# A change to a kernel

A Trainium2 kernel in raw Bass. Each change is traced through the code before it is run; then its result is given, and at the end why.

## The inputs

From the reference program:

~~~python
kernel_name = 'mk_adaln_ffn_d2_seqx_r4_0c89f5'
~~~

The reference program's inputs, by name, type and shape:

~~~text
x: float32 [4, 512, 512]
fside_BxSxS_0: float32 [4, 512, 512]
cond_512: float32 [4, 128]
L0_cond_w: float32 [512]
L0_cond_u: float32 [512]
L0_ffn_gate_w: float32 [8, 512]
L0_ffn_router_bias: float32 [8]
L0_ffn_W1: float32 [8, 512, 352]
L0_ffn_W3: float32 [8, 512, 352]
L0_ffn_W2: float32 [8, 352, 512]
L0_ffn_sw1: float32 [704, 512]
L0_ffn_sw3: float32 [704, 512]
L0_ffn_sw2: float32 [512, 704]
L1_cond_w: float32 [512]
L1_cond_u: float32 [512]
L1_ffn_gate_w: float32 [14, 512]
L1_ffn_cls_w: float32 [14, 512]
L1_ffn_extra_scale: float32 [14]
L1_ffn_extra_bias: float32 [14]
L1_ffn_wg: float32 [14, 352, 512]
L1_ffn_wu: float32 [14, 352, 512]
L1_ffn_wd: float32 [14, 512, 352]
L1_ffn_sg: float32 [704, 512]
L1_ffn_su: float32 [704, 512]
L1_ffn_sd: float32 [512, 704]
~~~

## The kernel

This version passes the check below. Parts that the changes do not touch are left out, as marked.

~~~python
from contextlib import ExitStack
import numpy as np
import concourse.bass as bass
from concourse import mybir
P = 128
B, T, D = 4, 512, 512
N = B * T
NT = N // P
C = D // P
F = 352
FC = -(-F // P)
EXPERTS = (8, 14)
K = 2
SLOTS = tuple(N * K // P + e for e in EXPERTS)
UP = C * 2 * F
WC = UP + FC * D
PIECES = ((0, UP // 2), (UP // 2, UP), (UP, WC))
NP, UPP = len(PIECES), 2
UP_PIECES, DOWN_PIECES = range(UPP), range(UPP, NP)
EM, SM = max(EXPERTS), max(SLOTS)
LAYERS = len(EXPERTS)
NW = LAYERS * B * C
AHEAD_X = 4
E30 = float(np.float32(np.exp(np.float32(30.0))))
def build(nc, x, kt, cond, wdec, ub, gates, bias, scale1, wts, out):
    f32, i32, f32r = mybir.dt.float32, mybir.dt.int32, mybir.dt.float32r
    ALU, ACT, AX = mybir.AluOpType, mybir.ActivationFunctionType, mybir.AxisListType
    ds = bass.ds
    ctx = ExitStack()
    with ctx:
        def sb(name, shape, dt=f32):
            return ctx.enter_context(nc.sbuf_tensor(name, shape, dt))
        def ps(name):
            return ctx.enter_context(nc.psum_tensor(name, [P, 512], f32))
        def sem(name):
            return ctx.enter_context(nc.semaphore(name))
        base_d = nc.dram_tensor("base_d", [N + P, D], f32, kind="Internal").ap()
        x1_d = nc.dram_tensor("x1_d", [N + P, D], f32, kind="Internal").ap()
        acc_d = (x1_d, out)
        xacc = sb("xacc", [P, NT, D])
        ratio = sb("ratio", [P, B, C, T])
        raw = sb("raw", [P, WC])
# ... lines 43 to 45 left out
        before = sb("before", [P, P])
# ... lines 47 to 65 left out
        wl = sb("wl", [P, LAYERS, C])
        ul = sb("ul", [P, NW])
        dec = sb("dec", [P, LAYERS, B, C])
        osc = sb("osc", [P, LAYERS, B, C])
        tf = sb("tf", [P, B])
        dfac, sfac = sb("dfac", [P, B]), sb("sfac", [P, B])
        gw = [sb("gw0", [P, C, EXPERTS[0]]), sb("gw1", [P, C, 2 * EXPERTS[1]])]
        biasb = [sb(f"biasb{l}", [P, EXPERTS[l]]) for l in range(LAYERS)]
        scaleb = sb("scaleb", [P, EXPERTS[1]])
        iota_e = sb("iota_e", [P, EM])
        rows_j = sb("rows_j", [P, NT])
# ... lines 77 to 94 left out
        def in_slot(l):
            n = SLOTS[l]
            return flat_ratio[:, K * NT * P:K * NT * (P + 2 * n)].rearrange("p (k a s) -> p k a s", k=K * NT, a=2)
        slot_w = sb("slot_w", [P, SM])
        slot_f = sb("slot_f", [P, 2, SM])
        slot_i = sb("slot_i", [P, SM], i32)
        CHANGED, ORD, UPCODE, DOWNCODE, OTHER, BUF = range(6)
# ... lines 102 to 107 left out
        XT, GT, Y, LG = ps("XT"), ps("GT"), ps("Y"), ps("LG")
# ... lines 109 to 141 left out
        wkv = sem("wkv")
# ... lines 143 to 147 left out
        U = [0, 2 * NT + SLOTS[0]]
        X = [0, 2 * NT + SLOTS[0]]
        V = [0, NT + SLOTS[0]]
        W = [0, 3 * NP]
        def static_buffer(m):
            return WC if m // NP % 3 == 1 else 0
        PARTS = {0: (("fin", 1),), 1: (("x", 0),), 2: (("fin", 2),), 3: (("x", 1),), 4: (("fin", 3),),
                 5: (("x", 2),), 7: (("fin", 4), ("x", 3))}
        LAST = {0: (("fin", 1), ("fin", 2), ("fin", 3))}
        AHEAD = 5
        def parts(b, k):
            table = LAST if b == B - 1 else PARTS
            before_k = sum(len(table.get(i, ())) for i in range(k))
            return [(kind, j, b * 8 + (AHEAD + before_k + n)) for n, (kind, j) in enumerate(table.get(k, ()))]
        block = ctx.enter_context(nc.Block())
        @block.sync
        def _(sp):
            def load_w(l, e, p, loaded):
                lo, hi = PIECES[p]
                sp.dma_start(raw[:, lo:hi], wts[l][ds(e, 1), :, lo:hi].rearrange("e p n -> (e p) n")).then_inc(loaded[p], 16)
            def load_x(l, t):
                sp.dma_start(xacc[:, t, :], (x, x1_d)[l][t * P:(t + 1) * P, :]).then_inc(xacc_in[t], 16)
            def store_base(l, t, q):
                sp.wait_ge(xT_sb, q + (2 * NT * l + 1))
                sp.dma_start(base_d[t * P:(t + 1) * P, :], btok[t % 2][:, :]).then_inc(base_out[t % 2], 16)
            def store_acc(l, t):
                sp.wait_ge(y_added, NT * l + t + 2)
                sp.dma_start(acc_d[l][t * P:(t + 1) * P, :], xacc[:, t, :]).then_inc(acc_out, 16)
            def load_ahead(l, s, pieces):
                changed = sp.value_load(tab[0:1, CHANGED, ds(s, 1)])
                with sp.If(changed > 0):
                    o = sp.value_load(tab[0:1, ORD, ds(s, 1)], min_val=0, max_val=EM - 1)
                    e = sp.value_load(chosen[0:1, ds(o + 2, 1)], min_val=0, max_val=EXPERTS[l] - 1)
                    for p in pieces:
                        sp.wait_ge(ex_lo[l], o * NP + (p + 2))
                        load_w(l, e, p, ex_in[l])
            for l in range(LAYERS):
                E, NS = EXPERTS[l], SLOTS[l]
# ... lines 186 to 233 left out
                load_ahead(l, 0, UP_PIECES)
                with sp.Fori(0, NS - 1) as s:
                    load_ahead(l, s, DOWN_PIECES)
                    load_ahead(l, s + 1, UP_PIECES)
# ... lines 238 to 242 left out
        def _(pool):
# ... lines 244 to 253 left out
            def iota(dst, pattern, base=0, by_row=0):
                nc.gpsimd.iota(dst, pattern, base=base, channel_multiplier=by_row,
                               allow_small_or_imprecise_dtypes=True).then_inc(consts, 1)
# ... lines 257 to 262 left out
            iota(spare1[:, :], [[1, 1]], N + 1, 1)
            def clamp(n, par):
                pool.wait_ge(exp_k, n + 1)
                pool.sem_inc(pool_on, 1)
                nc.gpsimd.tensor_scalar(ek[par][:, :], ek[par][:, :], E30, None, ALU.min).then_inc(min_k, 1)
                pool.wait_ge(exp_u, n + 1)
                pool.sem_inc(pool_on, 1)
                nc.gpsimd.tensor_scalar(euk[par][:, :], euk[par][:, :], E30, None, ALU.min).then_inc(min_u, 1)
            def products(n, par, load=True):
                pool.wait_ge(min_k, n + 1)
                if not (isinstance(n, int) and n == 0):
                    pool.wait_ge(wkv, n)
                nc.gpsimd.tensor_tensor(ekv[:, :], ek[par][:, :], kb[par][:, :], ALU.mult).then_inc(kv, 1)
                pool.wait_ge(min_u, n + 1)
                nc.gpsimd.tensor_tensor(eukv[:, :], euk[par][:, :], kb[par][:, :], ALU.mult).then_inc(ukv, 1)
                if load:
                    pool.wait_ge(ukv, n + 1)
                    pool.wait_ge(kv, n + 1)
                    pool.dma_start(kb[par][:, :], kt[ds(n + 2, 1), :, :].rearrange("n p t -> (n p) t")).then_inc(k_in[par], 16)
            def add_den(n, par):
                pool.wait_ge(min_u, n + 1)
                pool.wait_ge(den_sum, n + 1)
                nc.gpsimd.tensor_tensor(rec[:, :], rec[:, :], euk[par][:, :], ALU.add).then_inc(den, 1)
            def add_num(n):
                pool.wait_ge(num_sum, n + 1)
                pool.wait_ge(ukv, n + 1)
                nc.gpsimd.tensor_tensor(fwd[:, :], fwd[:, :], eukv[:, :], ALU.add).then_inc(num, 1)
            def gather(l, s):
                if s < AHEAD_X:
                    pool.wait_ge(slots_known, l + 1)
                    pool.wait_ge(x_lo, V[l] + NT)
                    pool.wait_ge(xT_ps, X[l] + 2 * NT)
                    for par in range(2):
                        pool.wait_ge(base_out[par], 16 * (NT // 2) * (l + 1))
                else:
                    pool.wait_ge(xT_ps, X[l] + 2 * NT + s - AHEAD_X + 1)
                if l == 0 and s == 0:
                    pool.wait_ge(spare_zero, 48)
                nc.gpsimd.indirect_dma_start(xs[s % AHEAD_X], None, base_d[:, :],
                                             bass.IndirectOffsetOnAxis(ap=slot_i[:, s:s + 1], axis=0)).then_inc(xs_in[s % AHEAD_X], 16)
            def add_rows(l, s):
                pool.wait_ge(y_copied, l * SLOTS[0] + s + 1)
                if s == 0:
                    pool.wait_ge(acc_out, 16 * NT * (l + 1))
                if l or s:
                    pool.wait_ge(y_out, 16 * (l * SLOTS[0] + s))
                nc.gpsimd.indirect_dma_start(acc_d[l][:, :], bass.IndirectOffsetOnAxis(ap=slot_i[:, s:s + 1], axis=0),
                                             yb[s % 2][:, :], None, compute_op=ALU.add).then_inc(y_out, 16)
            clamp(0, 0)
            for n in range(NW // 2):
                products(n, n % 2)
                add_den(n, n % 2)
                add_num(n)
                clamp(n + 1, (n + 1) % 2)
            for l in range(LAYERS):
                NS = SLOTS[l]
                for s in range(AHEAD_X):
                    gather(l, s)
                for s in range(NS):
                    if s + AHEAD_X < NS:
                        gather(l, s + AHEAD_X)
                    if s:
                        add_rows(l, s - 1)
                    n = NW // 2 + (s - 2) // 2
                    if l == 0 and 2 <= s < 2 + NW:
                        if s % 2 == 0:
                            products(n, n % 2, load=n + 2 < NW)
                            add_den(n, n % 2)
                        else:
                            add_num(n)
                            if n + 1 < NW:
                                clamp(n + 1, (n + 1) % 2)
                add_rows(l, NS - 1)
            o = pool.value_load(tab[0:1, ORD, NS - 1:NS], min_val=0, max_val=EM - 1)
            for p in range(NP):
                pool.wait_ge(ex_in[LAYERS - 1][p], o * 16 + 32)
                pool.sem_inc(raw_landed, 1)
        @block.scalar
        def _(act):
            def exps(n, par):
                act.wait_ge(k_in[par], 16 * (n // 2 + 1) if isinstance(n, int) else n * 8 + (16 - 8 * par))
                if not (isinstance(n, int) and n < 2):
                    act.wait_ge(wkv, n - 1)
                nc.scalar.activation(ek[par][:, :], kb[par][:, :], ACT.Exp).then_inc(exp_k, 1)
                nc.scalar.activation(euk[par][:, :], kb[par][:, :], ACT.Exp, bias=ul[:, ds(n, 1)]).then_inc(exp_u, 1)
            def part(l, kind, t, j, q):
                if kind == "x":
                    act.wait_ge(xT_ps, q + (X[l] + 1))
                    if t >= 4:
                        act.wait_ge(x_lo, t + (V[l] - 3))
                    nc.scalar.activation(bT[j], XT[:, :], ACT.Tanh, scale=0.5).then_inc(xT_sb, 1)
                else:
                    act.wait_ge(xT_ps, q + (X[l] + 1))
                    par = j % 2
                    if t >= 2:
                        act.wait_ge(base_out[par], 16 * (l * NT // 2 + t // 2))
                    elif l:
                        act.wait_ge(y_out, 16 * SLOTS[0])
                    nc.scalar.activation(btok[par][:, :], XT[:, :], ACT.Copy).then_inc(xT_sb, 1)
            def split_tile(l, t, j):
                act.wait_ge(bT_sb, t + (NT * l + 1))
                if t >= 2:
                    act.wait_ge(h3_ps, t * 2 + (U[l] - 1))
                elif l:
                    act.wait_ge(h3_ps, U[l])
                nc.scalar.activation(xTh[j % 2][:, :], bT[j % 4], ACT.Copy).then_inc(x_hi, 1)
            def tanh(u, par):
                act.wait_ge(h1_ps, u + 1)
                nc.scalar.activation(g[par][:, 0:F], h1[par][:, 0:F], ACT.Tanh, scale=0.5).then_inc(tanh_sb, 1)
            def split_g(u):
                act.wait_ge(gT_ps, u + 1)
                nc.scalar.activation(gTh[:, :], GT[:, 0:FC * P], ACT.Copy).then_inc(gT_hi, 1)
            def split_slot(l, s, par):
                act.wait_ge(xT_ps, s + (X[l] + 2 * NT + 1))
                if isinstance(s, int) and s == 0:
                    act.wait_ge(h3_ps, U[l] + 2 * NT - 2)
                else:
                    act.wait_ge(h3_ps, s + (U[l] + 2 * NT - 1))
                nc.scalar.activation(xTh[par][:, :], XT[:, :], ACT.Copy).then_inc(x_hi, 1)
            def copy_y(l, s, par, first=False):
                act.wait_ge(unit_done, U[l] + 2 * NT + s + 1)
                if first:
                    act.wait_ge(base_out[par], 16 * (NT // 2) * (l + 1))
                    act.wait_ge(slots_known, l + 1)
                else:
                    act.wait_ge(y_out, 16 * l * SLOTS[0] + 16 * (s - 1))
                nc.scalar.activation(yb[par][:, :], Y[:, :], ACT.Copy, scale=slot_w[:, ds(s, 1)]).then_inc(y_copied, 1)
            def static_hi(m):
                p, (lo, hi), at = m % NP, PIECES[m % NP], static_buffer(m)
                act.wait_ge(dw_in[p], 16 * (m // NP + 1))
                nc.scalar.activation(w_hi[:, at + lo:at + hi], raw[:, lo:hi], ACT.Copy).then_inc(dw_hi, 1)
            def changed(s):
                return act.value_load(tab[0:1, CHANGED, ds(s, 1)])
            def split_w(l, s, pieces, is_changed):
                with act.If(is_changed > 0):
                    o = act.value_load(tab[0:1, ORD, ds(s, 1)], min_val=0, max_val=EM - 1)
                    at = act.value_load(tab[0:1, OTHER, ds(s, 1)], min_val=0, max_val=WC)
                    for p in pieces:
                        lo, hi = PIECES[p]
                        act.wait_ge(ex_in[l][p], o * 16 + 16)
                        act.sem_inc(act_on, 1)
                        nc.scalar.activation(w_hi[:, ds(at + lo, hi - lo)], raw[:, lo:hi], ACT.Copy).then_inc(ex_hi[l], 1)
            act.wait_ge(wkv_p_in, 48)
            nc.scalar.activation(wl[:, :, :], wl[:, :, :], ACT.Exp).then_inc(astep, 1)
# ... lines 407 to 410 left out
            for n in range(2):
                exps(n, n)
            for l in range(LAYERS):
                NS = SLOTS[l]
# ... lines 415 to 420 left out
                else:
                    for m in range(NP):
                        static_hi(m)
                    exps(2, 0)
                    for t in range(2):
                        part(l, "x", t, t, t)
                    for m in range(NP, 2 * NP - 1):
                        static_hi(m)
                    exps(3, 1)
                    for t in range(2, 4):
                        part(l, "x", t, t, t)
                    static_hi(2 * NP - 1)
                    exps(4, 0)
                split_tile(l, 0, 0)
                part(l, "fin", 0, 0, 4)
# ... lines 436 to 439 left out
                def batch(b):
                    for k in range(8):
                        u = b * 8 + (U[l] + k)
                        last = b == B - 1
                        todo = parts(b, k)
                        if k == 7 and not last:
                            split_tile(l, b * 4 + 4, 4)
                        split_g(u)
                        if k in (0, 2, 4):
                            split_tile(l, b * 4 + (1 + k // 2), 1 + k // 2)
                        if k == 7 and not last:
                            kind, j, q = todo[0]
                            part(l, kind, b * 4 + 4, j, q)
                        if not (last and k == 7):
                            tanh(u + 1, (k + 1) % 2)
                        for kind, j, q in (todo[1:] if k == 7 else todo):
                            part(l, kind, b * 4 + (j if kind == "fin" else 4 + j), j, q)
                        if l == 0 and k % 2 == 0 and not last:
                            exps(b * C + (C + k // 2 + 1), (k // 2 + 1) % 2)
                        if last and k == 0:
                            route(l)
                def route(l):
                    n = NT * EXPERTS[l]
                    act.wait_ge(rt_dve, 3 * l + 1)
                    if l == 0:
                        nc.scalar.activation(rB[:, 0:n], rA[:, 0:n], ACT.Tanh, scale=0.5).then_inc(rt_act, 1)
                    else:
                        nc.scalar.activation(rB[:, 0:n].rearrange("p (t e) -> p t e", t=NT),
                                             rA[:, 0:2 * n].rearrange("p (t e) -> p t e", t=NT)[:, :, EM:], ACT.Tanh, scale=0.5).then_inc(rt_act, 1)
                        act.wait_ge(rt_dve, 6)
                        nc.scalar.activation(rB[:, 0:n], rB[:, 0:n], ACT.Exp).then_inc(rt_act, 1)
                for b in range(B):
                    batch(b)
                act.wait_ge(unit_done, U[l] + 2 * NT - 1)
                for m in range(2 * NP, 3 * NP):
                    static_hi(W[l] + m)
                for s in range(2):
                    split_slot(l, s, s)
                u0 = U[l] + 2 * NT
                tanh(u0, 0)
                def slot(s, par, up=True, ahead=True, first=False):
                    here = changed(s)
                    if up:
                        next_one = changed(s + 1)
                    split_g(s + u0)
                    split_w(l, s, DOWN_PIECES, here)
                    if up:
                        tanh(s + (u0 + 1), 1 - par)
                        split_w(l, s + 1, UP_PIECES[:1], next_one)
                    if ahead:
                        split_slot(l, s + 2, par)
                    if up:
                        split_w(l, s + 1, UP_PIECES[1:], next_one)
                    copy_y(l, s, par, first)
                split_w(l, 0, UP_PIECES, changed(0))
                for s in range(2):
                    slot(s, s, first=True)
                if l == 0:
                    with act.Fori(0, NW // 4 - 1) as i:
                        for k in range(4):
                            slot(i * 4 + (2 + k), k % 2)
                            if k % 2 == 0:
                                exps(i * 2 + (NW // 2 + 1 + k // 2), (k // 2 + 1) % 2)
                    for k in range(4):
                        slot(2 + NW - 4 + k, k % 2)
                        if k == 0:
                            exps(NW - 1, 1)
                    done = 2 + NW
                else:
                    done = 2
                with act.Fori(done // 2, NS // 2 - 1) as i:
                    for k in range(2):
                        slot(i * 2 + k, k)
                slot(NS - 2, 0, ahead=False)
                slot(NS - 1, 1, up=False, ahead=False)
        @block.vector
        def _(dve):
            done = {"n": 0}
            def link(ins):
                done["n"] += 1
                ins.then_inc(step, 1)
                dve.wait_ge(step, done["at"] + done["n"])
            done["at"] = 0
            def enter(i, per_round):
                done["base"], done["outer"], done["n"] = done["n"], done["at"], 0
                done["at"] = i * per_round + done["base"]
            def leave(rounds, per_round):
                assert done["n"] == per_round, done["n"]
                done["at"], done["n"] = done["outer"], done["base"] + rounds * per_round
            flat_dec = dec[:, :, :, :].rearrange("p l b c -> p (l b c)")
            flat_osc = osc[:, :, :, :].rearrange("p l b c -> p (l b c)")
            WKV_LINKS = 5
            def wkv_part(n, par, q, part):
                dec_n, osc_n = flat_dec[:, ds(n, 1)], flat_osc[:, ds(n, 1)]
                if part in (1, 3):
                    src = ek[par] if part == 1 else ekv
                    if part == 1:
                        if not (isinstance(n, int) and n == 0):
                            dve.wait_ge(wkv, n)
                        dve.wait_ge(min_k, n + 1)
                    else:
                        dve.wait_ge(den_sum, n + 1)
                        dve.wait_ge(kv, n + 1)
                    nc.vector.tensor_tensor_scan(fwd[:, :], dec_n.to_broadcast([P, T]), src[:, :], 0.0, ALU.mult, ALU.add)
                    link(nc.vector.tensor_tensor_scan(bwd[:, 0:T][:, ::-1], dec_n.to_broadcast([P, T]),
                                                      src[:, ::-1], 0.0, ALU.mult, ALU.add))
                elif part == 2:
                    nc.vector.scalar_tensor_tensor(rec[:, :], bwd[:, 1:T + 1], dec_n, fwd[:, :], ALU.mult, ALU.add).then_inc(den_sum, 1)
                elif part == 4:
                    nc.vector.scalar_tensor_tensor(fwd[:, :], bwd[:, 1:T + 1], dec_n, fwd[:, :], ALU.mult, ALU.add).then_inc(num_sum, 1)
                elif part in (5, 6):
                    if part == 5:
                        dve.wait_ge(den, n + 1)
                        link(nc.vector.tensor_scalar(rec[:, :], rec[:, :], 1e-8, None, ALU.max))
                    half = slice((part - 5) * T // 2, (part - 4) * T // 2)
                    link(nc.vector.reciprocal(rec[:, half], rec[:, half]))
                else:
                    dve.wait_ge(num, n + 1)
                    nc.vector.scalar_tensor_tensor(flat_ratio[:, ds(q * T, T)], fwd[:, :], osc_n, rec[:, :],
                                                   ALU.mult, ALU.mult).then_inc(wkv, 1)
            def finish(l, t, b, j):
                dve.wait_ge(xT_sb, use_x(t, b, j) + (2 * NT * l + 1))
                if l == 0:
                    dve.wait_ge(wkv, b * C + C)
                else:
                    dve.wait_ge(wkv, NW)
                nc.vector.scalar_tensor_tensor(bT[j].rearrange("p (c t) -> p c t", c=C), bT[j].rearrange("p (c t) -> p c t", c=C), 1.0,
                                               ratio[:, ds(b, 1), :, j * P:(j + 1) * P].rearrange("p a c t -> p (a c) t"),
                                               ALU.add, ALU.mult).then_inc(bT_sb, 1)
            def use_x(t, b, j):
                if t < 4:
                    return t
                return (b - 1) * 8 + (AHEAD + (1, 3, 5, 7)[j])
            def split_tile(l, t, j):
                dve.wait_ge(x_hi, t + (V[l] + 1))
                nc.vector.tensor_tensor(xTl[j % 2][:, :], bT[j % 4], xTh[j % 2][:, :].bitcast(f32), ALU.subtract).then_inc(x_lo, 1)
            def split_slot(l, s, par):
                dve.wait_ge(x_hi, s + (V[l] + NT + 1))
                nc.vector.tensor_tensor(xTl[par][:, :], XT[:, :], xTh[par][:, :].bitcast(f32), ALU.subtract).then_inc(x_lo, 1)
            def split_g(u):
                dve.wait_ge(gT_hi, u + 1)
                nc.vector.tensor_tensor(gTl[:, :], GT[:, 0:FC * P], gTh[:, :].bitcast(f32), ALU.subtract).then_inc(gT_lo, 1)
            def static_lo(m):
                p, (lo, hi), at = m % NP, PIECES[m % NP], static_buffer(m)
                dve.wait_ge(dw_hi, m + 1)
                nc.vector.tensor_tensor(w_lo[:, at + lo:at + hi], raw[:, lo:hi],
                                        w_hi[:, at + lo:at + hi].bitcast(f32), ALU.subtract).then_inc(dw_lo, 1)
            def changed(s):
                return dve.value_load(tab[0:1, CHANGED, ds(s, 1)])
            def split_w(l, s, pieces, is_changed):
                with dve.If(is_changed > 0):
                    o = dve.value_load(tab[0:1, ORD, ds(s, 1)], min_val=0, max_val=EM - 1)
                    at = dve.value_load(tab[0:1, OTHER, ds(s, 1)], min_val=0, max_val=WC)
                    for p in pieces:
                        lo, hi = PIECES[p]
                        dve.wait_ge(ex_hi[l], o * NP + (p + 1))
                        nc.vector.tensor_tensor(w_lo[:, ds(at + lo, hi - lo)], raw[:, lo:hi],
                                                w_hi[:, ds(at + lo, hi - lo)].bitcast(f32), ALU.subtract).then_inc(ex_lo[l], 1)
            def gate(u, par):
                dve.wait_ge(tanh_sb, u + 1)
                link(nc.vector.scalar_tensor_tensor(g[par][:, 0:F], g[par][:, 0:F], 1.0, h1[par][:, 0:F], ALU.add, ALU.mult))
                dve.wait_ge(h3_ps, u + 1)
                nc.vector.scalar_tensor_tensor(g[par][:, 0:F], g[par][:, 0:F], 0.5, h3[par][:, 0:F], ALU.mult, ALU.mult).then_inc(g_sb, 1)
            def add_shared(l, t):
                dve.wait_ge(unit_done, U[l] + 2 * t + 2)
                dve.wait_ge(xacc_in[t], 16 * (l + 1))
                nc.vector.tensor_tensor(xacc[:, t, :], xacc[:, t, :], Y[:, :], ALU.add).then_inc(y_added, 1)
            v3 = lambda l, a: a[:, 0:NT * EXPERTS[l]].rearrange("p (t e) -> p t e", t=NT)
            wide = lambda l, a: a[:, :].rearrange("p (t a) -> p t a", a=1).to_broadcast([P, NT, EXPERTS[l]])
            row = lambda l, a: a[:, 0:EXPERTS[l]].rearrange("p (a e) -> p a e", a=1).to_broadcast([P, NT, EXPERTS[l]])
            def route_scores(l):
                E = EXPERTS[l]
                n = NT * E
                a3, b3, c3 = v3(l, rA), v3(l, rB), v3(l, rC)
                dve.wait_ge(logits, NT * (l + 1))
                if l == 0:
                    dve.wait_ge(spare_zero, 48)
                    nc.vector.tensor_copy(rA[:, 0:n], LG[:, 0:n]).then_inc(rt_dve, 1)
                    dve.wait_ge(rt_act, 1)
                    link(nc.vector.tensor_scalar(b3, b3, 0.5, 0.5, ALU.mult, ALU.add))
                    link(nc.vector.tensor_tensor(a3, b3, row(0, biasb[0]), ALU.add))
                else:
                    both3 = rA[:, 0:2 * n].rearrange("p (t e) -> p t e", t=NT)
                    nc.vector.tensor_copy(rA[:, 0:2 * n], LG[:, 0:2 * n]).then_inc(rt_dve, 1)
                    dve.wait_ge(rt_act, 2)
                    link(nc.vector.scalar_tensor_tensor(b3, b3, 1.0, both3[:, :, E:], ALU.add, ALU.mult))
                    link(nc.vector.scalar_tensor_tensor(b3, b3, 0.5, both3[:, :, 0:E], ALU.mult, ALU.mult))
                    link(nc.vector.scalar_tensor_tensor(rB[:, 0:n], rB[:, 0:n], -1.0, rB[:, 0:n], ALU.mult, ALU.max))
                    link(nc.vector.tensor_reduce(m16[0][:, :], b3, AX.X, ALU.max))
                    nc.vector.tensor_tensor(b3, b3, wide(1, m16[0]), ALU.subtract).then_inc(rt_dve, 2)
                    dve.wait_ge(rt_act, 3)
                    link(nc.vector.tensor_reduce(m16[0][:, :], b3, AX.X, ALU.add))
                    link(nc.vector.reciprocal(m16[1][:, :], m16[0][:, :]))
                    link(nc.vector.tensor_tensor(b3, b3, wide(1, m16[1]), ALU.mult))
                    link(nc.vector.tensor_tensor(a3, b3, row(1, biasb[1]), ALU.add))
                    link(nc.vector.tensor_tensor(c3, b3, row(1, scaleb), ALU.mult))
                    link(nc.vector.tensor_scalar(rB[:, 0:n], rC[:, 0:n], 1.0, None, ALU.add))
            def route_choose(l, j):
# ... lines 638 to 641 left out
                link(nc.vector.tensor_tensor(c3, c3, row(l, iota_e), ALU.add))
                link(nc.vector.tensor_reduce(m16[1][:, :], c3, AX.X, ALU.min))
                link(nc.vector.tensor_tensor(v3(l, oh[j]), row(l, iota_e), wide(l, m16[1]), ALU.is_equal))
                if j + 1 < K:
# ... lines 646 to 658 left out
            def place_tables(l):
                E, NS = EXPERTS[l], SLOTS[l]
# ... lines 661 to 671 left out
                link(nc.vector.tensor_tensor_scan(ends[:, 0:E], ones[:, 0:E], ntiles[:, 0:E], 0.0, ALU.mult, ALU.add))
                link(nc.vector.tensor_scalar(counts[:, 0:E], ntiles[:, 0:E], 1.0, None, ALU.min))
                link(nc.vector.tensor_tensor_scan(filled[:, 0:E], ones[:, 0:E], counts[:, 0:E], 0.0, ALU.mult, ALU.add))
                NO = EM + 2
                ro = rD[:, 0:NO * E].rearrange("p (s e) -> p s e", s=NO)
                link(nc.vector.tensor_tensor(ro, by_slot(NO), over(filled, NO), ALU.is_gt))
                link(nc.vector.tensor_reduce(rB[:, 0:NO], ro, AX.X, ALU.add))
                nc.vector.tensor_scalar(chosen[:, :], rB[:, 0:NO], float(E - 1), None, ALU.min)
                rs = rD[:, 0:NS * E].rearrange("p (s e) -> p s e", s=NS)
                link(nc.vector.tensor_tensor(rs, by_slot(NS), over(ends, NS), ALU.is_gt))
# ... lines 682 to 684 left out
                order, changed = tabf[:, ORD, 0:NS], tabf[:, CHANGED, 0:NS]
                link(nc.vector.tensor_scalar(order, rB[:, 0:NS], filled[:, E - 1:E], None, ALU.min))
                nc.vector.memset(tabf[:, CHANGED, 0:1], 0.0)
                link(nc.vector.tensor_tensor(tabf[:, CHANGED, 1:NS], tabf[:, ORD, 1:NS], tabf[:, ORD, 0:NS - 1], ALU.subtract))
# ... lines 689 to 700 left out
            def place_tokens(l):
                E = EXPERTS[l]
# ... lines 703 to 716 left out
            def each(a, n):
                return a[:, :].rearrange("p (k a) -> p k a", a=1).to_broadcast([P, K * NT, n])
            def mark_rows(l):
                link(nc.vector.tensor_tensor(in_row, iota_q[:, :].rearrange("p (a q) -> p a q", a=1).to_broadcast([P, K * NT, P]),
                                             each(row_q, P), ALU.is_equal))
            def mark_slots(l):
                NS = SLOTS[l]
# ... lines 724 to 729 left out
            def know_slots(l):
                NS = SLOTS[l]
# ... lines 732 to 745 left out
            dve.wait_ge(astep, 3)
            link(nc.vector.tensor_scalar(tf[:, :], tf[:, :], 0.5, 0.5, ALU.mult, ALU.add))
            nc.vector.tensor_scalar(dfac[:, :], tf[:, :], 0.5, 0.5, ALU.mult, ALU.add)
            link(nc.vector.tensor_scalar(sfac[:, :], tf[:, :], 0.1, 0.4, ALU.mult, ALU.add))
            over_c = lambda a: a[:, :].rearrange("p (b a) -> p b a", a=1).to_broadcast([P, B, C])
            for l in range(LAYERS):
                nc.vector.tensor_tensor(dec[:, l, :, :], over_c(dfac),
                                        wl[:, l, :].rearrange("p (a c) -> p a c", a=1).to_broadcast([P, B, C]), ALU.mult)
                last = nc.vector.tensor_copy(osc[:, l, :, :], over_c(sfac))
            link(last)
            for c in range(C):
                for part in range(1, 8):
                    wkv_part(c, c % 2, c, part)
                for m in (range(NP), range(NP, 2 * NP - 1), range(2 * NP - 1, 2 * NP), ())[c]:
                    static_lo(m)
                if c == 0:
                    dve.wait_ge(consts, 12)
                    nc.vector.tensor_scalar(seg[:, :, :], seg[:, :, :], 1.0, None, ALU.min)
            turns = [range(2 * i, 2 * (i + 1)) for i in range(14)] + [range(0)] * 2
            for l in range(LAYERS):
                NS = SLOTS[l]
                if l == 0:
                    dve.wait_ge(params_in, 80)
                else:
                    dve.wait_ge(wkv, NW)
                    for m in range(NP):
                        static_lo(W[l] + m)
                finish(l, 0, 0, 0)
                split_tile(l, 0, 0)
                gate(U[l], 0)
                if l:
                    for m in range(NP, 2 * NP):
                        static_lo(W[l] + m)
                def wkv_turn(b, turn):
                    for i in turns[turn]:
                        c = i // 7
                        wkv_part(b * C + (C + c), c % 2, b * C + (C + c), i % 7 + 1)
                def batch(b):
                    last = b == B - 1
                    for k in range(8):
                        u = b * 8 + (U[l] + k)
                        if k == 7 and not last:
                            finish(l, b * 4 + 4, b + 1, 0)
                        split_g(u)
                        if k == 7 and not last:
                            split_tile(l, b * 4 + 4, 4)
                        for kind, j, q in parts(b, k):
                            if kind == "fin" and j < 4:
                                finish(l, b * 4 + j, b, j)
                        if l == 0 and not last:
                            wkv_turn(b, 2 * k)
                        if not (last and k == 7):
                            gate(u + 1, (k + 1) % 2)
                        if k in (0, 2, 4):
                            split_tile(l, b * 4 + (1 + k // 2), 1 + k // 2)
                        if k % 2:
                            add_shared(l, b * 4 + k // 2)
                        if l == 0 and not last:
                            wkv_turn(b, 2 * k + 1)
                        if last and k == 0:
                            route_scores(l)
                        if last and k in (0, 1):
                            route_choose(l, k)
                        if last and k == 2:
                            place_tables(l)
                        if last and k == 3:
                            place_tokens(l)
                        if last and k == 4:
                            mark_rows(l)
                        if last and k == 5:
                            mark_slots(l)
                        if last and k == 6:
                            know_slots(l)
                for b in range(B):
                    batch(b)
                for m in range(2 * NP, 3 * NP):
# ... lines 822 to 825 left out
                gate(u0, 0)
                def slot(s, par, n=None, q=None, first=False, mid=(), end=()):
                    here, next_one = changed(s), changed(s + 1)
                    split_g(s + u0)
                    split_w(l, s, DOWN_PIECES, here)
                    for part in mid:
                        wkv_part(n, first, q, part)
                    gate(s + (u0 + 1), 1 - par)
                    split_w(l, s + 1, UP_PIECES[:1], next_one)
                    if not (isinstance(s, int) and s + 2 >= NS):
                        split_slot(l, s + 2, par)
                    split_w(l, s + 1, UP_PIECES[1:], next_one)
                    for part in end:
                        wkv_part(n, first, q, part)
                split_w(l, 0, UP_PIECES, changed(0))
                for s in range(2):
                    slot(s, s)
                if l == 0:
                    halves_of_unit = (dict(mid=(1,), end=(2, 3, 4)), dict(mid=(5,), end=(6, 7)))
                    per = 4 + 2 * WKV_LINKS
                    with dve.Fori(0, NW // 4 - 1) as i:
                        enter(i, per)
                        for k in range(4):
                            slot(i * 4 + (2 + k), k % 2, i * 2 + (NW // 2 + k // 2), i * 2 + k // 2, k // 2, **halves_of_unit[k % 2])
                    leave(NW // 4 - 1, per)
                    for k in range(4):
                        n = NW - 2 + k // 2
                        slot(2 + NW - 4 + k, k % 2, n, n - NW // 2, k // 2, **halves_of_unit[k % 2])
                    start = 2 + NW
                else:
                    start = 2
                rounds = NS // 2 - 1 - start // 2
                with dve.Fori(0, rounds) as i:
                    enter(i, 2)
                    for k in range(2):
                        slot(i * 2 + (start + k), k)
                leave(rounds, 2)
                slot(NS - 2, 0)
                split_g(NS - 1 + u0)
                split_w(l, NS - 1, DOWN_PIECES, changed(NS - 1))
        @block.tensor
        def _(pe):
            def part(l, kind, t, j, q):
                if q == 0:
                    if l:
                        pe.wait_ge(x_lo, V[l])
                else:
                    pe.wait_ge(xT_sb, q + 2 * NT * l)
                if kind == "x":
                    pe.wait_ge(xacc_in[t], 16 * (l + 1))
                    src = xacc[:, t, :]
                else:
                    n = EXPERTS[0] if l == 0 else 2 * EXPERTS[1]
                    pe.wait_ge(bT_sb, t + (NT * l + 1))
                    src = bT[j % 4]
                    for c in range(C):
                        last = nc.tensor.matmul(LG[:, ds(t * n, n)], src[:, c * P:(c + 1) * P], gw[l][:, c, :], start=(c == 0), stop=(c == C - 1))
                    last.then_inc(logits, 1)
                for c in range(C):
                    last = nc.tensor.transpose(XT[:, c * P:(c + 1) * P], src[:, c * P:(c + 1) * P], ident[:, :])
                last.then_inc(xT_ps, 1)
            def up(par, xpar, buf):
                for ps_, off, s in ((h1, 0, h1_ps), (h3, F, h3_ps)):
                    for c in range(C):
                        at = buf * WC + c * 2 * F + off
                        hi, lo = (a[xpar][:, c * P:(c + 1) * P] for a in (xTh, xTl))
                        nc.tensor.matmul(ps_[par][:, 0:F], hi, w_hi[:, at:at + F], start=(c == 0), stop=False)
                        nc.tensor.matmul(ps_[par][:, 0:F], hi, w_lo[:, at:at + F], start=False, stop=False)
                        last = nc.tensor.matmul(ps_[par][:, 0:F], lo, w_hi[:, at:at + F], start=False, stop=(c == C - 1))
                    last.then_inc(s, 1)
            def transpose_g(u, par):
                pe.wait_ge(g_sb, u + 1)
                for j in range(FC):
                    last = nc.tensor.transpose(GT[:, j * P:(j + 1) * P], g[par][:, j * P:(j + 1) * P], ident[:, :])
                last.then_inc(gT_ps, 1)
            def down(u, buf, first, last_of):
                at = lambda j: buf * WC + UP + j * D
                for j in range(FC):
                    hi = gTh[:, j * P:(j + 1) * P]
                    nc.tensor.matmul(Y[:, :], hi, w_hi[:, at(j):at(j) + D], start=(first and j == 0), stop=False)
                    nc.tensor.matmul(Y[:, :], hi, w_lo[:, at(j):at(j) + D], start=False, stop=False)
                pe.wait_ge(gT_lo, u + 1)
                for j in range(FC):
                    last = nc.tensor.matmul(Y[:, :], gTl[:, j * P:(j + 1) * P], w_hi[:, at(j):at(j) + D],
                                            start=False, stop=(last_of and j == FC - 1))
                last.then_inc(unit_done, 1)
            def transpose_slot(l, s, at):
                pe.wait_ge(xs_in[at], (s - at) * (16 // AHEAD_X) + (16 + 16 * (l * SLOTS[0] // AHEAD_X)))
                if isinstance(s, int) and s == 0:
                    pe.wait_ge(xT_sb, 2 * NT * (l + 1))
                else:
                    pe.wait_ge(x_lo, s + (V[l] + NT))
                for c in range(C):
                    last = nc.tensor.transpose(XT[:, c * P:(c + 1) * P], xs[at][:, c * P:(c + 1) * P], ident[:, :])
                last.then_inc(xT_ps, 1)
            pe.wait_ge(consts, 12)
            pe.wait_ge(params_in, 80)
            for l in range(LAYERS):
                NS = SLOTS[l]
# ... lines 925 to 929 left out
                def weights(n):
                    pe.wait_ge(dw_lo, W[l] + n)
                def shared_up(u, k, t):
                    if k % 2 == 0:
                        pe.wait_ge(x_lo, t + (V[l] + 1))
                    up(k % 2, k // 2 % 2, k % 2)
                def batch(b):
                    last = b == B - 1
                    for k in range(8):
                        u = b * 8 + (U[l] + k)
                        todo = parts(b, k)
                        if last and k == 7:
                            pe.wait_ge(rt_dve, 3 if l == 0 else 8)
                            NS = SLOTS[l]
                            for i in range(K * NT):
                                done = nc.tensor.matmul(LG[:, 0:2 * NS], in_row[:, i, :], in_slot(l)[:, i, :, :].rearrange("p a s -> p (a s)"),
                                                        start=(i == 0), stop=(i == K * NT - 1))
                            done.then_inc(rt_pe, 1)
                        transpose_g(u, k % 2)
                        if k == 7 and not last:
                            kind, j, q = todo[0]
                            part(l, kind, b * 4 + 4, j, q)
                        if k == 0:
                            weights(NP + UPP)
                        if not (last and k == 7):
                            shared_up(u + 1, k + 1, b * 4 + (k + 1) // 2)
                        if k % 2 == 0:
                            if l and k == 0:
                                pe.wait_ge(y_copied, SLOTS[0])
                            pe.wait_ge(y_added, b * 4 + (NT * l + k // 2 + 1))
                        weights(2 * NP)
                        pe.wait_ge(gT_hi, u + 1)
                        down(u, k % 2, k % 2 == 0, k % 2 == 1)
                        for kind, j, q in (todo[1:] if k == 7 else todo):
                            part(l, kind, b * 4 + (j if kind == "fin" else 4 + j), j, q)
                        if last and k == 1:
                            pe.wait_ge(rt_dve, 2 if l == 0 else 7)
                            n = NT * EXPERTS[l]
                            nc.tensor.matmul(LG[:, 0:n], before[:, :], both[:, 0:n], start=True, stop=True)
                            nc.tensor.matmul(LG[:, 256:256 + n], ones[:, :], both[:, 0:n], start=True, stop=True).then_inc(rt_pe, 1)
# ... lines 970 to 975 left out
                u0 = U[l] + 2 * NT
                def load(row, s):
                    return pe.value_load(tab[0:1, row, ds(s, 1)])
                def slot_up(s, par, code):
# ... lines 980 to 985 left out
                    with pe.Else():
# ... lines 987 to 990 left out
                        with pe.Else():
                            pe.sem_inc(h1_ps, 1)
                            pe.sem_inc(h3_ps, 1)
                def slot(s, k, ahead=True, first=False):
                    par = k % 2
                    code = load(DOWNCODE, s)
                    if ahead:
                        ahead_code = load(UPCODE, s + 2)
                        transpose_slot(l, s + 2, (k + 2) % AHEAD_X)
                    if first:
                        pe.wait_ge(y_added, NT * (l + 1) + 1)
                    else:
                        pe.wait_ge(y_copied, s + SLOTS[0] * l)
                    pe.wait_ge(gT_hi, s + (u0 + 1))
                    with pe.If(code > BUF1):
                        pe.wait_ge(ex_lo[l], code & (BUF1 - 1))
                        pe.sem_inc(pe_on, 1)
                        down(s + u0, 1, True, True)
                    with pe.Else():
                        with pe.If(code > 0):
                            pe.wait_ge(ex_lo[l], code & (BUF1 - 1))
                            pe.sem_inc(pe_on, 1)
                            down(s + u0, 0, True, True)
                        with pe.Else():
                            pe.wait_ge(gT_lo, s + (u0 + 1))
                            pe.sem_inc(unit_done, 1)
                    if not (isinstance(s, int) and s == NS - 1):
                        transpose_g(s + (u0 + 1), 1 - par)
                    if ahead:
                        slot_up(s + 2, par, ahead_code)
# ... lines 1021 to 1034 left out
def pack_experts(up, gate, down):
    e = up.shape[0]
    both = np.concatenate([gate, up], axis=2).reshape(e, C, P, 2 * F).transpose(0, 2, 1, 3).reshape(e, P, UP)
    padded = np.zeros((e, FC * P, D), np.float32)
    padded[:, :F] = down
    low = padded.reshape(e, FC, P, D).transpose(0, 2, 1, 3).reshape(e, P, FC * D)
    return np.ascontiguousarray(np.concatenate([both, low], axis=2))
def kernel(x, fside_BxSxS_0, cond_512, L0_cond_w, L0_cond_u, L0_ffn_gate_w, L0_ffn_router_bias, L0_ffn_W1,
# ... lines 1043 to 1049 left out
    rep = lambda v, n: np.ascontiguousarray(np.broadcast_to(np.tile(a(v), n), (P, n * a(v).size)))
# ... lines 1051 to 1074 left out
    ap = {n: nc.dram_tensor(f"in_{n}", v.shape, mybir.dt.float32, kind="ExternalInput").ap() for n, v in ins.items()}
    out = nc.dram_tensor("out_x", (N + P, D), mybir.dt.float32, kind="ExternalOutput").ap()
# ... lines 1077 to 1081 left out
~~~

## The check

Each version is built for the chip and then run in the instruction-level simulator with its race detector on. The run must end, and the outputs must be finite and agree with the reference within bounds. A version can fail by a data race, a semaphore race, a deadlock, NaN or inf, wrong values, a read of memory that it has not written, or a refusal by the build. The simulator fills memory that was never written with NaN and refuses most reads of bytes that still belong to an earlier tile.

## Change 1, to the kernel above

~~~diff
--- before.py
+++ after.py
@@ -21,6 +21,10 @@
 LAYERS = len(EXPERTS)
 NW = LAYERS * B * C
 AHEAD_X = 4
+SLOT_UNITS = (NT * 2 + EXPERTS[0] - 4) // 4
+SLOT_ROUNDS = SLOT_UNITS // 2
+LATE = (3, 2, 2)
+assert NW // 2 + SLOT_UNITS + sum(LATE) == NW and SLOT_UNITS % 2
 E30 = float(np.float32(np.exp(np.float32(30.0))))
 def build(nc, x, kt, cond, wdec, ub, gates, bias, scale1, wts, out):
     f32, i32, f32r = mybir.dt.float32, mybir.dt.int32, mybir.dt.float32r
@@ -323,16 +327,23 @@
                         gather(l, s + AHEAD_X)
                     if s:
                         add_rows(l, s - 1)
-                    n = NW // 2 + (s - 2) // 2
-                    if l == 0 and 2 <= s < 2 + NW:
-                        if s % 2 == 0:
+                    n, k = NW // 2 + (s - 2) // 4, (s - 2) % 4
+                    if l == 0 and 2 <= s < 2 + 4 * SLOT_UNITS:
+                        if k == 0:
                             products(n, n % 2, load=n + 2 < NW)
+                        elif k == 1:
                             add_den(n, n % 2)
-                        else:
+                        elif k == 2:
                             add_num(n)
-                            if n + 1 < NW:
-                                clamp(n + 1, (n + 1) % 2)
+                            clamp(n + 1, (n + 1) % 2)
                 add_rows(l, NS - 1)
+                if l == 0:
+                    for n in range(NW - sum(LATE), NW):
+                        products(n, n % 2, load=n + 2 < NW)
+                        add_den(n, n % 2)
+                        add_num(n)
+                        if n + 1 < NW:
+                            clamp(n + 1, (n + 1) % 2)
             o = pool.value_load(tab[0:1, ORD, NS - 1:NS], min_val=0, max_val=EM - 1)
             for p in range(NP):
                 pool.wait_ge(ex_in[LAYERS - 1][p], o * 16 + 32)
@@ -456,6 +467,9 @@
                             part(l, kind, b * 4 + (j if kind == "fin" else 4 + j), j, q)
                         if l == 0 and k % 2 == 0 and not last:
                             exps(b * C + (C + k // 2 + 1), (k // 2 + 1) % 2)
+                        for n, at in enumerate(((0, 0), (0, 3), (0, 6), (1, 0), (1, 4), (2, 0)), NW - sum(LATE) + 1):
+                            if l and at == (b, k):
+                                exps(n, n % 2)
                         if last and k == 0:
                             route(l)
                 def route(l):
@@ -495,21 +509,22 @@
                 for s in range(2):
                     slot(s, s, first=True)
                 if l == 0:
-                    with act.Fori(0, NW // 4 - 1) as i:
-                        for k in range(4):
-                            slot(i * 4 + (2 + k), k % 2)
-                            if k % 2 == 0:
-                                exps(i * 2 + (NW // 2 + 1 + k // 2), (k // 2 + 1) % 2)
+                    with act.Fori(0, SLOT_ROUNDS) as i:
+                        for k in range(8):
+                            slot(i * 8 + (2 + k), k % 2)
+                            if k % 4 == 0:
+                                exps(i * 2 + (NW // 2 + 1 + k // 4), (k // 4 + 1) % 2)
                     for k in range(4):
-                        slot(2 + NW - 4 + k, k % 2)
+                        slot(2 + 8 * SLOT_ROUNDS + k, k % 2)
                         if k == 0:
-                            exps(NW - 1, 1)
-                    done = 2 + NW
+                            exps(NW // 2 + SLOT_UNITS, 1)
+                    done = 2 + 4 * SLOT_UNITS
                 else:
                     done = 2
-                with act.Fori(done // 2, NS // 2 - 1) as i:
-                    for k in range(2):
-                        slot(i * 2 + k, k)
+                if l:
+                    with act.Fori(done // 2, NS // 2 - 1) as i:
+                        for k in range(2):
+                            slot(i * 2 + k, k)
                 slot(NS - 2, 0, ahead=False)
                 slot(NS - 1, 1, up=False, ahead=False)
         @block.vector
@@ -562,7 +577,7 @@
                 if l == 0:
                     dve.wait_ge(wkv, b * C + C)
                 else:
-                    dve.wait_ge(wkv, NW)
+                    dve.wait_ge(wkv, NW // 2 + b * C + C)
                 nc.vector.scalar_tensor_tensor(bT[j].rearrange("p (c t) -> p c t", c=C), bT[j].rearrange("p (c t) -> p c t", c=C), 1.0,
                                                ratio[:, ds(b, 1), :, j * P:(j + 1) * P].rearrange("p a c t -> p (a c) t"),
                                                ALU.add, ALU.mult).then_inc(bT_sb, 1)
@@ -761,13 +776,15 @@
                 if c == 0:
                     dve.wait_ge(consts, 12)
                     nc.vector.tensor_scalar(seg[:, :, :], seg[:, :, :], 1.0, None, ALU.min)
+            def late_turns(b, turn):
+                todo = LATE[b] * 7
+                return range(todo * min(turn, 15) // 15, todo * min(turn + 1, 15) // 15)
             turns = [range(2 * i, 2 * (i + 1)) for i in range(14)] + [range(0)] * 2
             for l in range(LAYERS):
                 NS = SLOTS[l]
                 if l == 0:
                     dve.wait_ge(params_in, 80)
                 else:
-                    dve.wait_ge(wkv, NW)
                     for m in range(NP):
                         static_lo(W[l] + m)
                 finish(l, 0, 0, 0)
@@ -777,9 +794,13 @@
                     for m in range(NP, 2 * NP):
                         static_lo(W[l] + m)
                 def wkv_turn(b, turn):
-                    for i in turns[turn]:
-                        c = i // 7
-                        wkv_part(b * C + (C + c), c % 2, b * C + (C + c), i % 7 + 1)
+                    if l == 0:
+                        first, parts_of = b * C + C, turns[turn]
+                    else:
+                        first, parts_of = NW - sum(LATE[b:]), late_turns(b, turn)
+                    for i in parts_of:
+                        n = first + i // 7
+                        wkv_part(n, n % 2, n - l * NW // 2, i % 7 + 1)
                 def batch(b):
                     last = b == B - 1
                     for k in range(8):
@@ -792,7 +813,7 @@
                         for kind, j, q in parts(b, k):
                             if kind == "fin" and j < 4:
                                 finish(l, b * 4 + j, b, j)
-                        if l == 0 and not last:
+                        if not last:
                             wkv_turn(b, 2 * k)
                         if not (last and k == 7):
                             gate(u + 1, (k + 1) % 2)
@@ -800,7 +821,7 @@
                             split_tile(l, b * 4 + (1 + k // 2), 1 + k // 2)
                         if k % 2:
                             add_shared(l, b * 4 + k // 2)
-                        if l == 0 and not last:
+                        if not last:
                             wkv_turn(b, 2 * k + 1)
                         if last and k == 0:
                             route_scores(l)
@@ -841,25 +862,23 @@
                 for s in range(2):
                     slot(s, s)
                 if l == 0:
-                    halves_of_unit = (dict(mid=(1,), end=(2, 3, 4)), dict(mid=(5,), end=(6, 7)))
-                    per = 4 + 2 * WKV_LINKS
-                    with dve.Fori(0, NW // 4 - 1) as i:
+                    quarter = (dict(mid=(1,), end=(2,)), dict(mid=(3,), end=(4,)), dict(mid=(5,)), dict(mid=(6,), end=(7,)))
+                    per = 2 * (4 * 2 + WKV_LINKS) - 8
+                    with dve.Fori(0, SLOT_ROUNDS) as i:
                         enter(i, per)
-                        for k in range(4):
-                            slot(i * 4 + (2 + k), k % 2, i * 2 + (NW // 2 + k // 2), i * 2 + k // 2, k // 2, **halves_of_unit[k % 2])
-                    leave(NW // 4 - 1, per)
+                        for k in range(8):
+                            slot(i * 8 + (2 + k), k % 2, i * 2 + (NW // 2 + k // 4), i * 2 + k // 4, k // 4, **quarter[k % 4])
+                    leave(SLOT_ROUNDS, per)
                     for k in range(4):
-                        n = NW - 2 + k // 2
-                        slot(2 + NW - 4 + k, k % 2, n, n - NW // 2, k // 2, **halves_of_unit[k % 2])
-                    start = 2 + NW
-                else:
-                    start = 2
-                rounds = NS // 2 - 1 - start // 2
-                with dve.Fori(0, rounds) as i:
-                    enter(i, 2)
-                    for k in range(2):
-                        slot(i * 2 + (start + k), k)
-                leave(rounds, 2)
+                        n = NW // 2 + SLOT_UNITS - 1
+                        slot(2 + 8 * SLOT_ROUNDS + k, k % 2, n, n - NW // 2, 0, **quarter[k])
+                else:
+                    rounds = NS // 2 - 2
+                    with dve.Fori(0, rounds) as i:
+                        enter(i, 2)
+                        for k in range(2):
+                            slot(i * 2 + (2 + k), k)
+                    leave(rounds, 2)
                 slot(NS - 2, 0)
                 split_g(NS - 1 + u0)
                 split_w(l, NS - 1, DOWN_PIECES, changed(NS - 1))
~~~

### Trace

1. The diff in order, with B=4, C=4, NT=16, NW=32, SLOTS=(40, 46).
 - Constants: SLOT_UNITS = (32+8-4)//4 = 9, SLOT_ROUNDS = 4, LATE = (3, 2, 2). The assert holds: 16+9+7 = 32, and 9 is odd.
 - Pool: the unit work per slot is spread over four slots. Units 25..31 follow the last layer-0 `add_rows` (semaphores kv, ukv, den, num, min_k, min_u; buffers ek, euk, ekv, eukv, rec, fwd, kb).
 - Act batch: `exps(n, n % 2)` for n = 26..31 at six (b, k) places of layer 1.
 - Act slots: the loop has 8 slots per round, one exps per 4 slots; the rest loop runs for layer 1 only.
 - DVE `finish`: the layer-1 wait becomes `NW // 2 + b * C + C` on wkv.
 - DVE `late_turns` is new; `dve.wait_ge(wkv, NW)` at the start of layer 1 goes.
 - DVE `wkv_turn` now serves both layers and is called wherever `not last`.
 - DVE slots: a unit takes four slots (`quarter`), with new link counts.

2. Do the layer-0 slot trips agree across engines? DVE: 4 rounds of 8 slots cover s = 2..33, the tail 34..37, then `slot(NS - 2, 0)` is 38 and the closing lines 39. Act: the same 2..33, 34..37, then 38 and 39. Pool: `2 <= s < 2 + 4 * SLOT_UNITS` is 2..37. First unit n=16 at s=2; a middle one n=20 at s=18; the last n=24 at s=34. DVE gives n = 16+2i+k//4 with parity k//4, and the tail gives n=24, parity 0. All equal n % 2.

3. Does the link count hold? One unit links in part 1 (in its `if part in (1, 3)` branch), part 3, part 5 twice and part 6: five. Two units give 10, and eight gates give 8. `per = 2 * (4 * 2 + WKV_LINKS) - 8` is 26-8 = 18. The assert in `leave` is met.

4. Does Pool wait on DVE work that waits on Pool? For unit n at slots s..s+3: part 3 in slot s+1 needs kv, from Pool trip s, which first needs `y_copied` at s, thus Act's slot s-1. Part 5 in slot s+2 needs den, from trip s+1 behind `add_rows(s)`, thus Act's slot s. Part 7 at the end of slot s+3 needs num, from trip s+2, thus copy_y of slot s+1. Each Act slot named lies behind the DVE slot that waits, and split_g of those slots has already been issued by DVE. The exps in slot s for n+1 waits wkv >= n, met by the part 7 that ends slot s-1. No cycle appears in the printed lines; slot_up is partly left out.

5. Are the exps all there and in time? n=25 comes in the Act tail at k=0 (`NW // 2 + SLOT_UNITS`, parity 1), and Pool clamps it at s=36. The enumerate starts at 26 and gives 26 (0,0), 27 (0,3), 28 (0,6), 29 (1,0), 30 (1,4), 31 (2,0). For batch 0, late_turns has 21 parts: unit 25's part 7 (index 6) runs in turn 4, k=2; index 13 runs in turn 9, k=4; index 20 in turn 14, k=7. So exps(27), waiting wkv 26 at k=3, and exps(28), waiting wkv 27 at k=6, are served. exps(29) waits wkv 28, served by the end of DVE's batch 0. In batch 1, index 6 of 14 runs in turn 7, k=3, so exps(30) at k=4 is served. exps(31) waits wkv 30, served at the end of batch 1.

6. Does a late write hit ratio bytes that others use? q = n-16 is 9..15, flat columns 4608..8191. Layer 0's in_slot ends at 32*(128+80) = 6656, and its matmul reads in batch 3, k=7, before the slot phase begins; know_slots is left out, but wkv units already followed that routing. Layer 1's mark_rows and mark_slots come in batch 3, k=4 and 5, after the late units on the same engine queue. `finish` reads columns by `ds(b, 1)`: batch 2 needs q 8..11, batch 3 needs q 12..15.

7. Is each finish of layer 1 behind its data without waiting for something later on its own queue? `finish(l, 0, 0, 0)` needs wkv >= 20; 25 units are done after layer 0's slots. At k=7 the DVE runs `finish(l, b * 4 + 4, b + 1, 0)` at the top of the iteration.
 - b=0: wait 16+4+4 = 24; at least 25 done. Passes.
 - b=1: wait 16+8+4 = 28; units 25..27 ended in batch 0, so 28. Passes.
 - b=2: wait 16+12+4 = 32; this needs unit 31's part 7.

8. Which turn holds unit 31's part 7? In batch 2, first = 32 - 2 = 30 and todo = 14; the part is index 13. Turn 13 is range(14*13//15, 14*14//15) = range(12, 13). Turn 14 is range(13, 14). Turn 15 is range(14, 14), empty. So index 13 sits in turn 14, called as `wkv_turn(b, 2 * k)` with k=7.
 In that iteration the order is `finish(...)`, `split_g(u)`, `split_tile`, the parts, then `wkv_turn(b, 14)`. The finish waits wkv >= 32 with 31 counted. The only printed increment of wkv is `.then_inc(wkv, 1)` in part 7, issued by this same DVE program after the wait. The Trainium skill's page on the architecture gives each engine its own instruction stream with one program counter, so the later part 7 cannot pass the wait.

9. Can something excuse it? The layer-0 table `turns` places two parts in each of turns 0..13 and leaves 14 and 15 empty, so all its parts precede k=7; the layer-1 split ends one turn later. In batch 0 and batch 1 the same placement is harmless, because their finishes need only 24 and 28. In batch 2 there is no slack: LATE[2]=2 leaves exactly units 30 and 31. Could the count be one ahead? Products wait `wkv, n` for unit n, and the preparation units start at 0, so the count equals units done: 31 at that point.

10. Remaining check: Pool's late loop loads kb for n+2 < 32, units 25..29 bringing 27..31; the k_in wait 16*(n//2+1) matches two parities. The removed `dve.wait_ge(wkv, NW)` guarded finish only, whose new wait replaces it; the static_lo lines have their own dw_hi wait.

11. Weighing: the self-wait of DVE in layer 1, batch 2, k=7 holds on every schedule. No race was found earlier in the printed lines. The forecast is a hang: DVE waits for wkv 32, and the other engines stop behind it.

Verdict before the run: it deadlocks (chance of passing: 3 in 100).

### Result

The version deadlocked.

~~~text
DeadlockException: Deadlock detected!
simulate(): machine quiescent with 45 timeline(s) still parked — deadlock:
  core 0 I-14655: parked on SemWait { wait: SyncWait { sync_type: semaphore, id: 160, ant_name: Some("bT_sb"), wait_mode: sem_ge_imm, wait_value: Some(29), wait_reg: None }, receive_overhead_ns: 29 }
  core 0 I-1823: parked on SemWait { wait: SyncWait { sync_type: semaphore, id: 179, ant_name: Some("slots_known"), wait_mode: sem_ge_imm, wait_value: Some(2), wait_reg: None }, receive_overhead_ns: 8 }
  core 0 I-507: parked on SemWait { wait: SyncWait { sync_type: semaphore, id: 157, ant_name: Some("xT_sb"), wait_mode: sem_ge_i
~~~

## Trying a fix

Step 8 found this: bT_sb 29 is t=12 in layer 1, the finish held at wkv 32 before unit 31's part 7 in turn 14; slots_known 2 is Pool behind it. The message is cut. A repair must end late parts by turn 13, as `turns` does.

~~~diff
--- before.py
+++ after.py
@@ -779,5 +779,5 @@
             def late_turns(b, turn):
                 todo = LATE[b] * 7
-                return range(todo * min(turn, 15) // 15, todo * min(turn + 1, 15) // 15)
+                return range(todo * min(turn, 14) // 14, todo * min(turn + 1, 14) // 14)
             turns = [range(2 * i, 2 * (i + 1)) for i in range(14)] + [range(0)] * 2
             for l in range(LAYERS):
~~~

Unit 31's part 7 moves to turn 13, in k=6, so wkv reaches 32 before the finish at k=7. Batches 1 and 2 now take one part per turn; batch 0 still covers indices 0 to 20. The risk is parts running too early: unit 27's part 1 moves to turn 9, k=4, but exps(27) comes at k=3, and units 28 and 30 start after their exps. Aliases in left-out lines remain a small risk. Chance of passing: 88 in 100.

The patched version passed the check.

The pass confirms that ending the late parts one turn earlier cures the fault, and that nothing behind it fails the check; the patched version was not run on a chip. No wait is added, and the change stays whole: turn 14 loses its late part, and no late part moves by more than one turn. "A repair must end late parts by turn 13" is too strong: only unit 31's part 7 has to precede the finish, so turn 14 could instead be called before that finish (not run).

## Why change 1 failed

The deciding rule comes from the code and the Trainium skill's architecture page: each engine runs its own instruction stream with its own program counter, so a wait cannot be met by an increment that only the same program issues later.

The starting kernel ran all 32 units by the end of layer 0's slots, so its `dve.wait_ge(wkv, NW)` needed nothing from layer 1.

A chip would hang as well: the skill's page on hangs lists unsatisfiable semaphore waits as a cause (not run).

The trace in hindsight. The forecast of a hang was right. Steps 7 and 8 decided it, and both hold when recounted. The parked wait for bT_sb 29 shows that the earlier layer-1 finishes ran, so layer 0's slot phase, checked in steps 2 to 4, ended without a hang. The pass of the patched version bears out the slot phase's link count of 18 and the places of the late exps in step 5. Steps 4 and 6 lean partly on left-out lines (slot_up, know_slots, mark_slots); the deciding steps do not.

To carry over. When work is spread over turns in a loop and a wait on its count is moved into that loop, find the turn of the last increment and check that it precedes the wait on the same engine, especially in the last batch that holds such work, where no surplus units remain.
